# A change to a kernel

A Trainium2 kernel in raw Bass for eight cores. Each change is traced through the code before it is run; then its result is given, and at the end why.

## The inputs

From the reference program:

~~~python
kernel_name = 'mk_prb_d1_jaxref_r8_ec6bf3'
_drawn_inputs = setup_inputs
def setup_inputs(seed: int=0):
    np.random.seed(seed)
    _w = jnp.asarray
    def _L0_attn_setup():
        import jax, jax.numpy as jnp
        import numpy as np
        import math
        EMB = 128
        HEADS = 16
        B, S = (2, 256)
        key = jax.random.key(seed)
        k_x, k_wq, k_bq, k_wu, k_bu = jax.random.split(key, 5)
        lim = 1.0 / math.sqrt(EMB)
        x = jax.random.normal(k_x, (B, S, EMB), dtype=jnp.float32)
        wq = jax.random.uniform(k_wq, (EMB, EMB), jnp.float32, -lim, lim)
        bq = jax.random.uniform(k_bq, (EMB,), jnp.float32, -lim, lim)
        wu = jax.random.uniform(k_wu, (EMB, EMB), jnp.float32, -lim, lim)
        bu = jax.random.uniform(k_bu, (EMB,), jnp.float32, -lim, lim)
        return {'x': x, 'wq': wq, 'bq': bq, 'wu': wu, 'bu': bu}
    _L0_attn_in = _L0_attn_setup()
    def _L0_ffn_setup():
        import jax, jax.numpy as jnp
        import numpy as np
        D_IN, D_HID = (128, 512)
        def _ternary(key, shape):
            return jax.random.randint(key, shape, -1, 2).astype(jnp.float32)
        def _tlin(x, w, s):
            return jnp.einsum('bsi,oi->bso', x, w) * s
        key = jax.random.key(seed)
        ks = jax.random.split(key, 12)
        inv = lambda fan: 1.0 / np.sqrt(fan).astype(np.float32)
        return {'x': jax.random.normal(ks[0], (4, 256, D_IN), dtype=jnp.float32), 'w1_w': _ternary(ks[1], (D_HID, D_IN)), 'w1_s': jax.random.uniform(ks[2], (D_HID,), dtype=jnp.float32) * inv(D_IN), 'w2_w': _ternary(ks[3], (D_HID, D_IN)), 'w2_s': jax.random.uniform(ks[4], (D_HID,), dtype=jnp.float32) * inv(D_IN), 'h1_w': _ternary(ks[5], (D_HID, D_HID)), 'h1_s': jax.random.uniform(ks[6], (D_HID,), dtype=jnp.float32) * inv(D_HID), 'h2_w': _ternary(ks[7], (D_HID, D_HID)), 'h2_s': jax.random.uniform(ks[8], (D_HID,), dtype=jnp.float32) * inv(D_HID), 'w3_w': _ternary(ks[9], (D_IN, D_HID)), 'w3_s': jax.random.uniform(ks[10], (D_IN,), dtype=jnp.float32) * inv(D_HID)}
    _L0_ffn_in = _L0_ffn_setup()
    _d = {'L0_attn_x': _L0_attn_in['x'], 'L0_attn_wq': _L0_attn_in['wq'], 'L0_attn_bq': _L0_attn_in['bq'], 'L0_attn_wu': _L0_attn_in['wu'], 'L0_attn_bu': _L0_attn_in['bu'], 'L0_ffn_w1_w': _L0_ffn_in['w1_w'], 'L0_ffn_w1_s': _L0_ffn_in['w1_s'], 'L0_ffn_w2_w': _L0_ffn_in['w2_w'], 'L0_ffn_w2_s': _L0_ffn_in['w2_s'], 'L0_ffn_h1_w': _L0_ffn_in['h1_w'], 'L0_ffn_h1_s': _L0_ffn_in['h1_s'], 'L0_ffn_h2_w': _L0_ffn_in['h2_w'], 'L0_ffn_h2_s': _L0_ffn_in['h2_s'], 'L0_ffn_w3_w': _L0_ffn_in['w3_w'], 'L0_ffn_w3_s': _L0_ffn_in['w3_s']}
    _x0 = _d['L0_attn_x']
    _d['L0_attn_x'] = jax.random.normal(jax.random.fold_in(jax.random.key(seed), 1), (32, 256, 128), dtype=_x0.dtype)
    del _x0
    return _d
def setup_inputs(seed=0):
    import zlib
    import numpy as np
    out = dict(_drawn_inputs(seed))
    spreads = {}
    factors = {}
    for name, (base, spread) in spreads.items():
        noise = np.random.default_rng([zlib.crc32(name.encode()), seed]).standard_normal(out[name].shape)
        drawn = base * np.exp(spread * noise) if base else spread * noise
        out[name] = jnp.asarray(drawn.astype(out[name].dtype))
    for name, factor in factors.items():
        out[name] = (out[name] * factor).astype(out[name].dtype)
    return out
~~~

## The kernel

This version passes the check below. Parts that the changes do not touch are left out, as marked.

~~~python
from contextlib import ExitStack
import numpy as np
import concourse.bass as bass
from concourse import mybir
from concourse.alu_op_type import AluOpType as ALU
F32 = mybir.dt.float32
F32R = mybir.dt.float32r
I32 = mybir.dt.int32
I16 = mybir.dt.int16
ACT = mybir.ActivationFunctionType
AX = mybir.AxisListType
CORES = 8
BATCH, SEQ, EMB, HID = 32, 256, 128, 512
TOKENS = BATCH * SEQ // CORES
P = 128
HEADS = 16
HD = EMB // HEADS
NJ = EMB // HD
POS = SEQ
BLOCK_TOK = SEQ // NJ
EPS = 1e-5
SCORE_SCALE = 1.0 / float(np.sqrt(EMB))
TT = 512
TILES = TOKENS // TT
SUB = TT // P
SUBS = TOKENS // P
KB = HID // P
QUAD = 32
QUADS = P // QUAD
HALVES = QUAD // BLOCK_TOK
PARTS = QUAD // HD
CHUNKS = POS // P
GROUPS = SUBS * HALVES
PAIRS = NJ // CHUNKS
PAIR = CHUNKS * HD
UP = 0
# ... lines 37 to 39 left out
WCOLS = W3 + KB * P
SECTIONS = (UP, H1), (H1, H2), (H2, W3), (W3, WCOLS)
LOADS = (UP, UP + 2 * P), (UP + 2 * P, UP + 4 * P), (UP + 4 * P, H1), (H1, H2), (H2, W3), (W3, WCOLS)
UP_LOAD = 0, 1, 2, 2
SCALES, BIAS_U = 0, 4 * KB + 1
IDENT = BIAS_U + 1
SMALL_A = IDENT + P
WQ = SMALL_A
BIAS_Q = WQ + P
WU = BIAS_Q + P
SMALL = WU + P
LARGEST_EXPONENT = 60.0
E_RING = 3
UNITS = TILES * KB
UP_SLOTS = 3
SCORE_SLOTS = 3
WARM_UPS = 12
RING = 4
STORES = (0, 2), (2, 4), (4, 6), (6, 7), (7, 8)
def fast(nc, io, mem, sem, general):
    bank = mem["bank"]
# ... lines 61 to 64 left out
    q_full, v_flat, probs = mem["q_full"], mem["v_flat"], mem["probs"]
# ... lines 66 to 74 left out
    def keys(s):
        return moved_slots[s % RING][:, 0].rearrange("p (h c n) -> p h c n", h=HALVES, c=CHUNKS)
    def queries(s):
        return moved_slots[s % RING][:, 1].rearrange("p (h n) -> p h n", h=HALVES)
    def up_slot(k):
        return bank[:, 2 * (k % UP_SLOTS):2 * (k % UP_SLOTS) + 2]
    def hidden_bank(n):
        return bank[:, (4 + n) % 6]
    def score_slot(i):
        first = 2 * ((i + 1) % SCORE_SLOTS)
        return bank[:, first:first + 2]
    def sub_bank(s):
        return bank[:, 6 + s % 2]
    def weighted(s, h, c, g):
        return v_aug[:, s, g * HALVES + h].rearrange("p (v b) -> p b v", b=CHUNKS)[:, c]
    def flip_area(s):
        return sub_bank(s)[:, P:2 * P]
    def project_area(s):
        if s >= SUBS - 3:
            return bank[:, s - (SUBS - 3), 0:P]
        return sub_bank(s)[:, 2 * P:3 * P]
    with nc.Block() as block:
        @block.sync
        def _(sp):
            x = io["x"].rearrange("p (u s e) -> u p s e", u=TILES, s=SUB)
            def load_raw(n):
                first, end = LOADS[n]
                sp.dma_start(raw[:, first:end], io["weights"][:, first:end]).then_inc(sem[f"raw_loaded{n}"], 16)
            def move_turned(s):
                sp.wait_ge(sem["turned"], (CHUNKS + 1) * (s + 1))
                if s < 2:
                    sp.wait_ge(sem["up_done"], UNITS)
                elif s < RING:
                    sp.wait_ge(sem["hidden_done"], 2 * UNITS)
                else:
                    sp.wait_ge(sem["scores_done"], 2 * HALVES * (s - RING + 1))
                sp.dma_start(moved_slots[s % RING].bitcast(F32), turned[:, s % 2]).then_inc(sem[f"moved{s % RING}"], 16)
            def move_values(u):
                sp.wait_ge(sem["v_spread"], CHUNKS * (u + 1))
                if u == 0:
                    sp.wait_ge(sem["gated_high_done"], UNITS - 2)
                    sp.wait_ge(sem["gated_low_done"], UNITS - 2)
                    sp.wait_ge(sem["gated_low_pool"], 2)
                for n in range(P // BLOCK_TOK):
                    sp.dma_start(v_aug[:, u * SUB:(u + 1) * SUB, n, 0:PAIR], v_flat[n * BLOCK_TOK:(n + 1) * BLOCK_TOK, u].rearrange("t m s e -> t (m s) e")
                                 ).then_inc(sem[f"v_moved{u}"], 16)
            def store(first, end):
                if end > SUBS - 2:
                    sp.wait_ge(sem["tail_added"], end - (SUBS - 2))
                else:
                    sp.wait_ge(sem["attention_added"], end)
                sp.dma_start(io["out"][:, first * P:end * P], y_sum[:, first * P:end * P]).then_inc(sem["y_stored"], 16)
            sp.dma_start(x_nat[:, 0], x[0]).then_inc(sem["x_loaded0"], 16)
            sp.dma_start(mem["small"][:, 0:SMALL_A], io["small"][:, 0:SMALL_A]).then_inc(sem["small_a_loaded"], 16)
            sp.dma_start(x_nat[:, 1], x[1]).then_inc(sem["x_loaded1"], 16)
            load_raw(0)
            load_raw(1)
            load_raw(2)
            sp.wait_ge(sem["x_loaded0"], 16)
            load_raw(3)
            sp.dma_start(mem["small"][:, SMALL_A:SMALL], io["small"][:, SMALL_A:SMALL]).then_inc(sem["small_b_loaded"], 16)
            sp.dma_start(y_sum[:], io["xT"]).then_inc(sem["xT_loaded"], 16)
            load_raw(4)
            load_raw(5)
            for u in range(TILES):
                move_values(u)
            for s in range(SUBS):
                move_turned(s)
            for first, end in STORES:
                store(first, end)
            general["sync"](sp)
        @block.gpsimd
        def _(pool):
            pool.memset(mem["minus_half"][:], -0.5).then_inc(sem["const_set"], 1)
            pool.wait_ge(sem["const_set"], 1)
            def power(u):
                pool.wait_ge(sem["var_ready"], u + 1)
                nc.gpsimd.tensor_tensor(mem["rstd"][:, u], mem["var_eps"][:, u], mem["minus_half"][:], ALU.pow).then_inc(sem["rstd_ready"], 1)
            def round_up_weights(b):
                pool.wait_ge(sem[f"raw_loaded{UP_LOAD[b]}"], 16)
                at = UP + 2 * b * P
                nc.gpsimd.tensor_copy(w_hi[:, at:at + 2 * P], raw[:, at:at + 2 * P]).then_inc(sem["up_rounded"], 1)
            def round_weights(n):
                first, end = SECTIONS[n]
                pool.wait_ge(sem[f"raw_loaded{n + 2}"], 16)
                for at in range(first, end, HID):
                    if n == 1 and at == first + 3 * HID:
                        gated_high(1)
                        gated_low(1)
                    nc.gpsimd.tensor_copy(w_hi[:, at:at + HID], raw[:, at:at + HID]).then_inc(sem["w_rounded"], 1)
            def square_norms(u):
                pool.wait_ge(sem["q_added"], u + 1)
                q = q_full[:, u].rearrange("p s e -> p (s e)")
                nc.gpsimd.tensor_tensor(q_square[:, u], q, q, ALU.mult).then_inc(sem["squared"], 1)
                heads = q_square[:, u].rearrange("p (n d) -> p n d", d=HD)
                for step, half in enumerate((HD // 2, HD // 4, HD // 8)):
                    pool.wait_ge(sem["squared"], 4 * u + step + 1)
                    to = heads[:, :, 0:half] if half > 1 else mem["norms"][:, u * SUB * NJ:(u + 1) * SUB * NJ].unsqueeze(2)
                    nc.gpsimd.tensor_tensor(to, heads[:, :, 0:half], heads[:, :, half:2 * half], ALU.add).then_inc(sem["squared"], 1)
            def q_low(u):
                pool.wait_ge(sem["q_high_done"], u + 1)
                parts = q_parts[:, u].rearrange("p s j c d -> p (s j) c d")
                nc.gpsimd.tensor_tensor(parts[:, :, 1], q_full[:, u].rearrange("p s (j d) -> p (s j) d", d=HD), parts[:, :, 0].bitcast(F32),
                                        ALU.subtract).then_inc(sem["q_low_done"], 1)
            def gated_high(k):
                pool.wait_ge(sem["gated"], k + 1)
                nc.gpsimd.tensor_copy(up_hi[:, k // KB, k % KB], hf[:, k]).then_inc(sem["gated_high_pool"], 1)
            def gated_low(k):
                pool.wait_ge(sem["gated_high_pool"], k + 1)
                high, low = up_hi[:, k // KB, k % KB], up_lo[:, k // KB, k % KB]
                nc.gpsimd.tensor_tensor(low, hf[:, k], high.bitcast(F32), ALU.subtract).then_inc(sem["gated_low_pool"], 1)
            def set_ones():
                pool.wait_ge(sem["gated_high_done"], UNITS - 2)
                pool.wait_ge(sem["gated_low_done"], UNITS - 2)
                pool.wait_ge(sem["gated_low_pool"], 2)
                pool.memset(v_aug[:, :, :, PAIR:], 1.0).then_inc(sem["ones_set"], 1)
            power(0)
            round_up_weights(0)
            power(1)
            round_up_weights(2)
            round_up_weights(3)
            gated_high(0)
            gated_low(0)
            round_weights(1)
            round_weights(2)
            q_low(0)
            square_norms(0)
            q_low(1)
            square_norms(1)
            round_weights(3)
            set_ones()
            general["gpsimd"](pool)
        @block.vector
        def _(dve):
            dve.memset(mid_lo[:, 0, 0].bitcast(F32), 0.0).then_inc(sem["zeros_set"], 1)
            dve.memset(mem["ones_row"][:], 1.0).then_inc(sem["ones_ready"], 1)
            def statistics(u):
                dve.wait_ge(sem[f"x_loaded{u}"], 16)
                for s in range(SUB):
                    nc.vector.bn_stats(out=mem["stats"][:, u, s], in_=x_nat[:, u, s]).then_inc(sem["stats_done"], 1)
            def variance(u):
                dve.wait_ge(sem["stats_done"], SUB * (u + 1))
                for s in range(SUB):
                    nc.vector.bn_aggr(out=mem["moments"][:, u, s], in_=mem["stats"][:, u, s]).then_inc(sem["moments_done"], 1)
                dve.wait_ge(sem["moments_done"], SUB * (u + 1))
                nc.vector.tensor_scalar(mem["var_eps"][:, u], mem["moments"][:, u, :, 1], EPS, None, ALU.add).then_inc(sem["var_ready"], 1)
            def centre(s):
                dve.wait_ge(sem["moments_done"], s + 1)
                nc.vector.tensor_scalar(xn_nat[:, 0, s], x_nat[:, 0, s], mem["moments"][:, 0, s, 0:1], None, ALU.subtract).then_inc(sem["centred"], 1)
            def scale(s):
                dve.wait_ge(sem["rstd_ready"], 1)
                dve.wait_ge(sem["centred"], s + 1)
                nc.vector.tensor_scalar(xn_nat[:, 0, s], xn_nat[:, 0, s], mem["rstd"][:, 0, s:s + 1], None, ALU.mult).then_inc(sem["scaled"], 1)
            def normalise(u):
                dve.wait_ge(sem["moments_done"], SUB * (u + 1))
                dve.wait_ge(sem["rstd_ready"], u + 1)
                for s in range(SUB):
                    nc.vector.tensor_scalar(xn_nat[:, u, s], x_nat[:, u, s], mem["moments"][:, u, s, 0:1], mem["rstd"][:, u, s:s + 1],
                                            ALU.subtract, ALU.mult).then_inc(sem["normed"], 1)
            def xn_low(u):
                dve.wait_ge(sem["transposed"], u + 1)
                dve.wait_ge(sem["xn_hi_done"], u + 1)
                nc.vector.tensor_tensor(xn_lo[:, u], sub_bank(u), xn_hi[:, u].bitcast(F32), ALU.subtract).then_inc(sem["xn_lo_done"], 1)
            def add_bias_q(u):
                dve.wait_ge(sem["q_product"], u + 1)
                nc.vector.tensor_tensor(q_full[:, u], sub_bank(u).rearrange("p (s e) -> p s e", s=SUB),
                                        mem["bias_q"].unsqueeze(1).broadcast_to([P, SUB, P]), ALU.add).then_inc(sem["q_added"], 1)
            def gate(k):
                u, b = divmod(k, KB)
                dve.wait_ge(sem["silu_done"], k + 1)
                nc.vector.scalar_tensor_tensor(out=hf[:, k], in0=up_slot(k)[:, 1], scalar=scales[:, KB + b:KB + b + 1],
                                               in1=silu_out[:, k % UP_SLOTS], op0=ALU.mult, op1=ALU.mult).then_inc(sem["gated"], 1)
            def gated_low(k):
                dve.wait_ge(sem["gated_high_done"], k - 1)
                high, low = up_hi[:, k // KB, k % KB], up_lo[:, k // KB, k % KB]
                nc.vector.tensor_tensor(low, hf[:, k], high.bitcast(F32), ALU.subtract).then_inc(sem["gated_low_done"], 1)
# ... lines 251 to 260 left out
            def judge_weights(n):
                first, end = SECTIONS[n]
                dve.wait_ge(sem[f"raw_loaded{n + 2}"], 16)
                if n == 0:
                    dve.wait_ge(sem["raw_loaded0"], 16)
                    dve.wait_ge(sem["raw_loaded1"], 16)
                low_halves = raw[:, first:end].bitcast(I16).rearrange("p (w two) -> p w two", two=2)[:, :, 0]
                nc.vector.tensor_reduce(out=mem["low_bits"][:, n:n + 1], in_=low_halves, axis=AX.X, op=ALU.max, apply_absolute_value=True
                                        ).then_inc(sem["weights_judged"], 1)
            def worst_low_bits():
                dve.wait_ge(sem["weights_judged"], len(SECTIONS))
                nc.vector.tensor_reduce(out=mem["largest"][:, 1:2], in_=mem["low_bits"][:], axis=AX.X, op=ALU.max).then_inc(sem["worst_ready"], 1)
            def largest_norms():
                dve.wait_ge(sem["squared"], 4 * TILES)
                nc.vector.tensor_reduce(out=mem["largest"][:, 0:1], in_=mem["norms"][:], axis=AX.X, op=ALU.max).then_inc(sem["largest_done"], 1)
            def peak_score():
                dve.wait_ge(sem["largest_flipped"], 1)
                nc.vector.tensor_reduce(out=mem["peak"][:, 0:1], in_=flip_area(0)[0:1], axis=AX.X, op=ALU.max).then_inc(sem["peak_done"], 1)
            def shift():
                dve.wait_ge(sem["peak_spread"], 1)
                nc.vector.tensor_scalar(mem["shift"][:], project_area(0)[:, 0:1], -SCORE_SCALE, None, ALU.mult).then_inc(sem["shift_ready"], 1)
            def raise_flag():
                parts = mem["flag_parts"]
                dve.wait_ge(sem["worst_flipped"], 1)
                dve.wait_ge(sem["peak_done"], 1)
                nc.vector.tensor_reduce(out=mem["peak"][:, 1:2], in_=flip_area(1)[0:1], axis=AX.X, op=ALU.max).then_inc(sem["flag_steps"], 1)
                nc.vector.tensor_scalar(parts[:, 0:1], mem["peak"][:, 0:1], LARGEST_EXPONENT / SCORE_SCALE, None, ALU.is_le).then_inc(sem["flag_steps"], 1)
                dve.wait_ge(sem["flag_steps"], 2)
                nc.vector.scalar_tensor_tensor(out=parts[:, 1:2], in0=mem["peak"][:, 1:2], scalar=0.0, in1=parts[:, 0:1],
                                               op0=ALU.not_equal, op1=ALU.subtract).then_inc(sem["flag_steps"], 1)
                dve.wait_ge(sem["flag_steps"], 3)
                nc.vector.tensor_scalar(mem["flag"][:], parts[:, 1:2], -1.0, None, ALU.not_equal).then_inc(sem["flag_ready"], 1)
            def turn(s):
                src = q_parts[:, s // SUB, s % SUB].bitcast(F32)
                dve.wait_ge(sem["q_low_done"], s // SUB + 1)
                if s < 2:
                    dve.wait_ge(sem["transposed"], TILES)
                else:
                    dve.wait_ge(sem[f"moved{(s - 2) % RING}"], 16 * ((s - 2) // RING + 1))
                for c in range(CHUNKS):
                    nc.vector.transpose(turned[:, s % 2, 0].rearrange("p (h c t m) -> p c m h t", h=HALVES, c=CHUNKS, m=PAIRS)[:, c],
                                        src.rearrange("p (m b) c d -> p b m (c d)", b=CHUNKS)[:, c].unsqueeze(2).broadcast_to([P, PAIRS, 2, 2 * HD])).then_inc(sem["turned"], 1)
                nc.vector.transpose(turned[:, s % 2, 1].rearrange("p (h j t) -> p j h t", h=HALVES, j=NJ),
                                    src.unsqueeze(3).broadcast_to([P, NJ, 2, 2, HD])).then_inc(sem["turned"], 1)
            def turn_outputs(s):
                dve.wait_ge(sem["pv_done"], HALVES * (s + 1))
                nc.vector.transpose(o_tok[:, s % 2], sub_bank(s)).then_inc(sem["o_turned"], 1)
                by_head = o_tok[:, s % 2].rearrange("p (j v) -> p j v", v=QUAD)
                dve.wait_ge(sem["o_turned"], s + 1)
                nc.vector.reciprocal(o_inv[:, s % 2], by_head[:, :, HD]).then_inc(sem["o_inverted"], 1)
                dve.wait_ge(sem["o_inverted"], s + 1)
                if s >= 2:
                    dve.wait_ge(sem["o_flipped"], s - 1)
                nc.vector.tensor_tensor(o_nat[:, s % 2].rearrange("p (j d) -> p j d", d=HD), by_head[:, :, 0:HD],
                                        o_inv[:, s % 2].unsqueeze(2).broadcast_to([P, NJ, HD]), ALU.mult).then_inc(sem["o_normed"], 1)
            def features_out(s):
                dve.wait_ge(sem["o_flipped"], s + 1)
                if s >= 2:
                    dve.wait_ge(sem["projected"], s - 1)
                nc.vector.tensor_copy(o_feat[:, 0, (s % 2) * P:(s % 2 + 1) * P], flip_area(s)).then_inc(sem["o_copied"], 1)
            def add_attention(s):
                dve.wait_ge(sem["projected"], s + 1)
                dve.wait_ge(sem["ff_added"], s // SUB + 1)
                to = y_sum[:, s * P:(s + 1) * P]
                nc.vector.scalar_tensor_tensor(out=to, in0=project_area(s), scalar=mem["bias_u"], in1=to, op0=ALU.add, op1=ALU.add
                                               ).then_inc(sem["attention_added"], 1)
            def add_feed_forward(u):
                dve.wait_ge(sem["down_done"], u + 1)
                dve.wait_ge(sem["xT_loaded"], 16)
                to = y_sum[:, u * TT:(u + 1) * TT]
                nc.vector.scalar_tensor_tensor(out=to, in0=sub_bank(u), scalar=scales[:, 4 * KB:4 * KB + 1], in1=to, op0=ALU.mult, op1=ALU.add
                                               ).then_inc(sem["ff_added"], 1)
# ... lines 333 to 369 left out
                    judge_weights(2)
                    worst_low_bits()
                if n == 11:
                    peak_score()
                if n == 13:
                    shift()
                if n == 14:
                    raise_flag()
                hidden_low(n)
            turn(2)
            add_feed_forward(0)
            turn(3)
            add_feed_forward(1)
            for s in range(SUBS - 2):
                turn_outputs(s)
                if s == SUBS - 3:
                    ahead = dve.mark_branch_hint_location()
                    flag = general["flagged"](dve)
                features_out(s)
                if s + RING < SUBS:
                    turn(s + RING)
                add_attention(s)
            turn_outputs(SUBS - 2)
            turn_outputs(SUBS - 1)
            general["vector"](dve, flag, ahead)
        @block.scalar
        def _(act):
            def load_table(function):
                nc.scalar.activation(mem["table_row"][:], mem["ones_row"][0:1, 0:1], function).then_inc(sem["tables_loaded"], 1)
            def spread_values(u):
                act.wait_ge(sem["q_added"], u + 1)
                for c in range(CHUNKS):
                    nc.scalar.activation(v_flat[:, u].rearrange("p m s (d c) -> p c m s d", c=CHUNKS)[:, c], q_full[:, u].rearrange("p s (m c d) -> p c m s d", m=PAIRS, c=CHUNKS)[:, c],
                                         ACT.Identity).then_inc(sem["v_spread"], 1)
            def scale(s):
                act.wait_ge(sem["rstd_ready"], 1)
                act.wait_ge(sem["centred"], s + 1)
                nc.scalar.activation(xn_nat[:, 0, s], xn_nat[:, 0, s], ACT.Identity, scale=mem["rstd"][:, 0, s:s + 1]).then_inc(sem["scaled_act"], 1)
            def round_up_weights(b):
                act.wait_ge(sem[f"raw_loaded{UP_LOAD[b]}"], 16)
                at = UP + 2 * b * P
                nc.scalar.activation(w_hi[:, at:at + 2 * P], raw[:, at:at + 2 * P], ACT.Identity).then_inc(sem["up_rounded_act"], 1)
            def xn_high(u):
                act.wait_ge(sem["transposed"], u + 1)
                nc.scalar.activation(xn_hi[:, u], sub_bank(u), ACT.Identity).then_inc(sem["xn_hi_done"], 1)
            def xn_whole(u):
                act.wait_ge(sem["xn_lo_done"], u + 1)
                nc.scalar.activation(xn_full[:, u], sub_bank(u), ACT.Identity).then_inc(sem["xn_full_done"], 1)
            def silu(k):
                act.wait_ge(sem["up_done"], k + 1)
                if k >= UP_SLOTS:
                    act.wait_ge(sem["gated"], k - UP_SLOTS + 1)
                nc.scalar.activation(silu_out[:, k % UP_SLOTS], up_slot(k)[:, 0], ACT.Silu, scale=scales[:, k % KB:k % KB + 1]).then_inc(sem["silu_done"], 1)
            def gated_high(k):
                act.wait_ge(sem["gated"], k + 1)
                nc.scalar.activation(up_hi[:, k // KB, k % KB], hf[:, k], ACT.Identity).then_inc(sem["gated_high_done"], 1)
            def q_high(u):
                act.wait_ge(sem["q_added"], u + 1)
                nc.scalar.activation(q_parts[:, u].rearrange("p s j c d -> p (s j) c d")[:, :, 0], q_full[:, u].rearrange("p s (j d) -> p (s j) d", d=HD),
                                     ACT.Identity).then_inc(sem["q_high_done"], 1)
            def gelu(n):
                layer, k = divmod(n, UNITS)
                b = k % KB
                act.wait_ge(sem["hidden_done"], n + 1)
                nc.scalar.activation(hidden_bank(n), hidden_bank(n), ACT.Gelu, scale=scales[:, (2 + layer) * KB + b:(2 + layer) * KB + b + 1]
                                     ).then_inc(sem["gelu_done"], 1)
            def hidden_high(n):
                layer, k = divmod(n, UNITS)
                act.wait_ge(sem["gelu_done"], n + 1)
                if layer == 1:
                    act.wait_ge(sem["hidden_done"], UNITS)
                nc.scalar.activation(hidden_out[layer][0][:, k // KB, k % KB], hidden_bank(n), ACT.Identity).then_inc(sem["high_done"], 1)
            def exponents(n, half):
                act.wait_ge(sem["scores_done"], 2 * n + half + 1)
                if n == 0 and half == 0:
                    act.wait_ge(sem["shift_ready"], 1)
                if n >= E_RING and half == 0:
                    act.wait_ge(sem["pv_done"], n - E_RING + 1)
                nc.scalar.activation(probs[:, n % E_RING, half].rearrange("p g m -> p (g m)"), score_slot(2 * n + half).rearrange("p g n -> p (g n)"),
                                     ACT.Exp, bias=mem["shift"][:, 0:1], scale=SCORE_SCALE).then_inc(sem["exp_done"], 1)
            def last_features(s):
                act.wait_ge(sem["o_flipped"], s + 1)
                act.wait_ge(sem["projected"], s - 1)
                nc.scalar.activation(o_feat[:, 0, (s % 2) * P:(s % 2 + 1) * P], flip_area(s), ACT.Identity).then_inc(sem["tail_copied"], 1)
            def last_sums(s):
                act.wait_ge(sem["projected"], s + 1)
                nc.scalar.activation(y_sum[:, s * P:(s + 1) * P], project_area(s), ACT.Identity, bias=mem["bias_u"]).then_inc(sem["tail_added"], 1)
            def last_blocks():
                for s in (SUBS - 2, SUBS - 1):
                    last_features(s)
                    last_sums(s)
            act.wait_ge(sem["ones_ready"], 1)
            load_table(ACT.Silu)
            for s in range(SUB // 2, SUB):
                scale(s)
            xn_high(0)
            round_up_weights(1)
            for k in range(UNITS):
                silu(k)
                if k == 1:
                    xn_high(1)
                if KB <= k < 2 + KB:
                    gated_high(k - 2)
            act.wait_ge(sem["tables_loaded"], 1)
            load_table(ACT.Gelu)
            for k in range(KB, UNITS):
# ... lines 476 to 478 left out
                gelu(n)
                if n < 2 * UNITS - 1:
                    hidden_high(n)
                if n == 0:
                    xn_whole(1)
                if n == 3:
                    q_high(0)
                if n == 4:
                    q_high(1)
                if n == 5:
                    spread_values(0)
                if n == 6:
                    spread_values(1)
            act.wait_ge(sem["tables_loaded"], 2)
            load_table(ACT.Exp)
            for n in range(GROUPS):
                for half in range(2):
                    exponents(n, half)
            general["scalar"](act, last_blocks)
        @block.tensor
        def _(pe):
            def warm_up(times, to):
                for _ in range(times):
                    nc.tensor.matmul(to, zeros[:, 0:P], zeros, start=True, stop=True)
            def flip_inputs(u):
                for s in range(SUB) if u else (0, 2, 1, 3):
                    if u:
                        pe.wait_ge(sem["normed"], s + 1)
                    elif s < SUB // 2:
                        pe.wait_ge(sem["scaled"], s + 1)
                    else:
                        pe.wait_ge(sem["scaled_act"], s - SUB // 2 + 1)
                    last = nc.tensor.transpose(sub_bank(u)[:, s * P:(s + 1) * P], xn_nat[:, u, s], mem["ident"])
                last.then_inc(sem["transposed"], 1)
            def q_product(u):
                if u == 0:
                    pe.wait_ge(sem["small_b_loaded"], 16)
                pe.wait_ge(sem["xn_full_done"], u + 1)
                pe.wait_ge(sem["xn_hi_done"], u + 1)
                pe.wait_ge(sem["xn_lo_done"], u + 1)
                for s in range(SUB):
                    last = nc.tensor.matmul(sub_bank(u)[:, s * P:(s + 1) * P], xn_full[:, u, s * P:(s + 1) * P], mem["wq"], start=True, stop=True)
                last.then_inc(sem["q_product"], 1)
            def up(k):
                u, b = divmod(k, KB)
# ... lines 524 to 531 left out
                for n, a in enumerate((xn_hi, xn_lo)):
                    if b == 0 and n == 1:
                        pe.wait_ge(sem["xn_lo_done"], u + 1)
                    for half in range(2):
                        at = UP + (2 * b + half) * P
                        last = nc.tensor.matmul(up_slot(k)[:, half], w_hi[:, at:at + P], a[:, u], start=(n == 0), stop=(n == 1))
                last.then_inc(sem["up_done"], 1)
            def hidden(n):
                layer, k = divmod(n, UNITS)
# ... lines 541 to 547 left out
                for i in range(KB):
# ... lines 549 to 557 left out
                    for part, h in enumerate((high, low)):
                        last = nc.tensor.matmul(hidden_bank(n), w_hi[:, at + i * HID:at + i * HID + P], h[:, u, i], start=(i == 0 and part == 0),
                                                stop=(i == KB - 1 and part == 1))
                last.then_inc(sem["hidden_done"], 1)
            def down(u):
                if u == 0:
                    pe.wait_ge(sem["w_rounded"], 2 * KB + 1)
                    pe.wait_ge(sem["shift_ready"], 1)
                else:
                    pe.wait_ge(sem["flag_ready"], 1)
                for i in range(KB):
                    pe.wait_ge(sem["low_done"], UNITS + u * KB + i + 1)
                    for part, h in enumerate((up_hi, up_lo)):
                        last = nc.tensor.matmul(sub_bank(u), w_hi[:, W3 + i * P:W3 + (i + 1) * P], h[:, u, i], start=(i == 0 and part == 0),
                                                stop=(i == KB - 1 and part == 1))
                last.then_inc(sem["down_done"], 1)
            def flip_largest():
                pe.wait_ge(sem["largest_done"], 1)
                pe.wait_ge(sem["q_added"], 1)
                nc.tensor.transpose(flip_area(0)[0:1], mem["largest"][:, 0:1], mem["ident"]).then_inc(sem["largest_flipped"], 1)
            def spread_peak():
                pe.wait_ge(sem["peak_done"], 1)
                pe.wait_ge(sem["ones_ready"], 1)
                nc.tensor.matmul(project_area(0)[:, 0:1], mem["ones_row"][:], mem["peak"][:, 0:1], start=True, stop=True).then_inc(sem["peak_spread"], 1)
            def flip_worst():
                pe.wait_ge(sem["worst_ready"], 1)
                pe.wait_ge(sem["q_added"], 2)
                nc.tensor.transpose(flip_area(1)[0:1], mem["largest"][:, 1:2], mem["ident"]).then_inc(sem["worst_flipped"], 1)
            def scores(n, halves):
                s, h = divmod(n, HALVES)
                if h == 0:
                    pe.wait_ge(sem[f"moved{s % RING}"], 16 * (s // RING + 1))
                last = {}
                for c in range(CHUNKS):
                    for g in range(2 * halves[0], 2 * halves[-1] + 2):
                        rows = slice(g * QUAD, (g + 1) * QUAD)
                        to = score_slot(2 * n + g // 2)[:, g % 2, c * POS:(c + 1) * POS]
                        last = nc.tensor.matmul(to, keys(s)[rows, h, c], queries(s)[rows, h], start=True, stop=True)
                        if c == CHUNKS - 1 and g % 2 == 1:
                            last.then_inc(sem["scores_done"], 1)
            def weighted_values(n):
                s, h = divmod(n, HALVES)
                pe.wait_ge(sem["exp_done"], 2 * n + 2)
                if h == 0:
                    pe.wait_ge(sem[f"v_moved{s // SUB}"], 16 * (P // BLOCK_TOK))
                    if s == 0:
                        pe.wait_ge(sem["ones_set"], 1)
                    if s < 2:
                        pe.wait_ge(sem["ff_added"], s + 1)
                    elif s == SUBS - 1:
                        pe.wait_ge(sem["o_copied"], s - 1)
                    else:
                        pe.wait_ge(sem["attention_added"], s - 1)
                for c in range(CHUNKS):
                    for g in range(QUADS):
                        rows = slice(g * QUAD, (g + 1) * QUAD)
                        out = sub_bank(s)[rows].rearrange("p (j t) -> p j t", j=NJ)[:, :, h * BLOCK_TOK:(h + 1) * BLOCK_TOK]
                        last = nc.tensor.matmul(out, weighted(s, h, c, g), probs[:, n % E_RING, g // 2, g % 2, c * POS:(c + 1) * POS],
                                                start=(c == 0), stop=(c == CHUNKS - 1))
                last.then_inc(sem["pv_done"], 1)
            def flip_outputs(s):
                pe.wait_ge(sem["o_normed"], s + 1)
                nc.tensor.transpose(flip_area(s), o_nat[:, s % 2], mem["ident"]).then_inc(sem["o_flipped"], 1)
            def project(s):
                pe.wait_ge(sem["o_copied"], s + 1)
                if s == SUBS - 3:
                    pe.wait_ge(sem["exp_done"], 2 * GROUPS - 2)
                nc.tensor.matmul(project_area(s), mem["wu"], o_feat[:, 0, (s % 2) * P:(s % 2 + 1) * P], start=True, stop=True).then_inc(sem["projected"], 1)
            def old_sums(s):
                pe.wait_ge(sem["exp_done"], 2 * GROUPS)
                pe.wait_ge(sem["ff_added"], TILES)
                nc.tensor.matmul(project_area(s), mem["ident"], y_sum[:, s * P:(s + 1) * P], start=True, stop=False)
            def project_onto_sums(s):
                pe.wait_ge(sem["tail_copied"], s - (SUBS - 2) + 1)
                nc.tensor.matmul(project_area(s), mem["wu"], o_feat[:, 0, (s % 2) * P:(s % 2 + 1) * P], start=False, stop=True).then_inc(sem["projected"], 1)
            def last_blocks():
                project_onto_sums(SUBS - 2)
                flip_outputs(SUBS - 1)
                project_onto_sums(SUBS - 1)
            pe.wait_ge(sem["zeros_set"], 1)
            warm_up(WARM_UPS, bank[:, 3])
            pe.wait_ge(sem["small_a_loaded"], 16)
            flip_inputs(0)
            warm_up(2, bank[:, 3])
            for k in range(UNITS):
                up(k)
                if k == 1:
                    flip_inputs(1)
            for n in range(2 * UNITS - 1):
                hidden(n)
                if n == 2:
                    q_product(0)
# ... lines 650 to 653 left out
                if n == 12:
                    spread_peak()
                if n == 13:
                    flip_worst()
            pe.wait_ge(sem["low_done"], 12)
            scores(0, (0,))
            hidden(2 * UNITS - 1)
            pe.wait_ge(sem["low_done"], 14)
            scores(0, (1,))
            down(0)
            pe.wait_ge(sem["low_done"], 16)
            scores(1, (0,))
            pe.wait_ge(sem["exp_done"], 1)
            scores(1, (1,))
            down(1)
            for n in range(2, GROUPS):
                s, h = divmod(n, HALVES)
                if n == GROUPS - 2:
                    ahead = pe.mark_branch_hint_location()
                pe.wait_ge(sem["exp_done"], 2 * n - 1)
                scores(n, (0, 1))
                weighted_values(n - 2)
                if h == 0 and s >= 2:
                    flip_outputs(s - 2)
                if h == 1 and 2 <= s < SUBS - 1:
                    project(s - 2)
            project(SUBS - 3)
            weighted_values(GROUPS - 2)
            weighted_values(GROUPS - 1)
            flag = general["flagged"](pe)
            flip_outputs(SUBS - 2)
            old_sums(SUBS - 2)
            old_sums(SUBS - 1)
            general["tensor"](pe, flag, ahead, last_blocks)
def general_programs(nc, io, mem, sem):
    ring, pair, misc = mem["bank"][:, 0:4], mem["bank"][:, 4:6], mem["bank"][:, 6:8]
    xn, scales, y_sum = mem["xn_full"], mem["scales"], mem["y_sum"]
    raw = mem["raw"]
    hidden_a = mem["hf"][:].rearrange("p (u b) t -> p u b t", u=TILES)
    hidden_b = mem["probs"][:, 0:TILES].rearrange("p u i j t -> p u (i j) t")
    gate_out = mem["probs"][:, E_RING - 1, 0, 0]
    heads, values = mem["rows"][:, 0, 0].rearrange("p s e -> p (s e)").rearrange("p (h n) -> p h n", h=HALVES), mem["values"][:]
    row_probs, key_probs = (mem["probs"][:, 0, 0, half].rearrange("p (c k) -> p c k", c=CHUNKS) for half in range(2))
    o_tok, o_inv, o_nat, o_feat = mem["o_tok"][:, 0], mem["o_inv"][:, 0], mem["o_nat"][:, 0], mem["o_feat"][:, 0, 0:P]
    units = [(u, b) for u in range(TILES) for b in range(KB)]
    blocks = [(s, h, g) for s in range(SUBS) for h in range(HALVES) for g in range(QUADS)]
    per_sub = HALVES * QUADS
    hidden_layers = [(layer, u, b) for layer in range(2) for u, b in units]
    def s_(name):
        return sem["general_" + name]
    def flagged(engine):
        engine.wait_ge(sem["flag_ready"], 1)
        return engine.value_load(mem["flag"][0:1, 0:1])
    def sync(sp):
        flag = flagged(sp)
        sp.wait_ge(sem["y_stored"], 16 * len(STORES))
        with sp.If(flag != 0):
            sp.dma_start(y_sum[:], io["xT"]).then_inc(s_("xT_loaded"), 16)
            sp.wait_ge(s_("attention_added"), SUBS)
            sp.dma_start(io["out"], y_sum[:]).then_inc(s_("stored"), 16)
            sp.wait_ge(s_("stored"), 16)
    def gpsimd(pool):
        flag = flagged(pool)
        pool.wait_ge(sem["pv_done"], GROUPS)
        with pool.If(flag != 0):
            pool.memset(values, 1.0).then_inc(s_("ones_set"), 1)
    def tensor(pe, flag, ahead, last_blocks):
        def up(k, u, b):
            if k >= 1:
                pe.wait_ge(s_("gated"), k)
            for half in range(2):
                at = UP + (2 * b + half) * P
                last = nc.tensor.matmul(ring[:, half], raw[:, at:at + P], xn[:, u], start=True, stop=True)
            last.then_inc(s_("up_done"), 1)
        def hidden(n, layer, u, b):
            if n == 0:
                pe.wait_ge(s_("gated"), len(units))
            else:
                pe.wait_ge(s_("gelu_done"), n)
            h, at = ((hidden_a, H1), (hidden_b, H2))[layer]
            for i in range(KB):
                last = nc.tensor.matmul(ring[:, 0], raw[:, at + i * HID + b * P:at + i * HID + (b + 1) * P], h[:, u, i],
                                        start=(i == 0), stop=(i == KB - 1))
            last.then_inc(s_("hidden_done"), 1)
        def down(u):
            pe.wait_ge(s_("gelu_done"), len(hidden_layers))
            for i in range(KB):
                last = nc.tensor.matmul(pair[:, u], raw[:, W3 + i * P:W3 + (i + 1) * P], hidden_a[:, u, i], start=(i == 0), stop=(i == KB - 1))
            last.then_inc(s_("down_done"), 1)
        def one_block(n, s, h, g):
            rows = slice(g * QUAD, g * QUAD + HD)
# ... lines 745 to 748 left out
            for c in range(CHUNKS):
                last = nc.tensor.matmul(ring[:, 2, c * HD:(c + 1) * HD], heads[rows, h, c * P:(c + 1) * P], mem["ident"][rows, rows], start=True, stop=True)
            last.then_inc(s_("v_done"), 1)
            if n >= 1:
                pe.wait_ge(s_("exp_done"), CHUNKS * n)
            for c in range(CHUNKS):
                last = nc.tensor.matmul(ring[:, 0, c * POS:(c + 1) * POS], heads[rows, h, c * P:(c + 1) * P], heads[rows, h], start=True, stop=True)
            last.then_inc(s_("scores_done"), 1)
            pe.wait_ge(s_("exp_done"), CHUNKS * (n + 1))
            if n >= 1:
                pe.wait_ge(s_("probs_out"), n)
            for key in range(CHUNKS):
                for c in range(CHUNKS):
                    at = key * POS + c * P
                    last = nc.tensor.transpose(ring[:, 1, at:at + P], row_probs[:, c, key * P:(key + 1) * P], mem["ident"])
            last.then_inc(s_("flipped"), 1)
            pe.wait_ge(s_("probs_out"), n + 1)
            pe.wait_ge(s_("v_out"), n + 1)
# ... lines 767 to 769 left out
            for key in range(CHUNKS):
                last = nc.tensor.matmul(out, values[:, key], key_probs[:, key], start=(key == 0), stop=(key == CHUNKS - 1))
            last.then_inc(s_("pv_done"), 1)
        def project(s):
            pe.wait_ge(s_("o_normed"), s + 1)
            if s >= 1:
                pe.wait_ge(s_("o_copied"), s)
            nc.tensor.transpose(misc[:, 1, 0:P], o_nat, mem["ident"]).then_inc(s_("o_flipped"), 1)
            pe.wait_ge(s_("o_copied"), s + 1)
            if s >= 1:
                pe.wait_ge(s_("attention_added"), s)
            nc.tensor.matmul(ring[:, 3, 0:P], mem["wu"], o_feat, start=True, stop=True).then_inc(s_("projected"), 1)
        pe.br_eq(flag, 0, on_true="tensor_last", on_false="tensor_general").branch_hint(ahead)
        with nc.body("tensor_general", valid_engines=[pe.engine]):
# ... lines 784 to 799 left out
    def scalar(act, last_blocks):
        flag = flagged(act)
        act.br_eq(flag, 0, on_true="scalar_last", on_false="scalar_general")
        with nc.body("scalar_general", valid_engines=[act.engine]):
            last_blocks()
            for k, (u, b) in enumerate(units):
                act.wait_ge(s_("up_done"), k + 1)
                nc.scalar.activation(gate_out, ring[:, 0], ACT.Silu, scale=scales[:, b:b + 1]).then_inc(s_("silu_done"), 1)
            for n, (layer, u, b) in enumerate(hidden_layers):
                act.wait_ge(s_("hidden_done"), n + 1)
                at = (2 + layer) * KB + b
                nc.scalar.activation((hidden_b, hidden_a)[layer][:, u, b], ring[:, 0], ACT.Gelu, scale=scales[:, at:at + 1]).then_inc(s_("gelu_done"), 1)
            for n in range(len(blocks)):
                act.wait_ge(s_("shift_ready"), n + 1)
# ... lines 814 to 824 left out
        def gate(k, u, b):
            dve.wait_ge(s_("silu_done"), k + 1)
            nc.vector.scalar_tensor_tensor(out=hidden_a[:, u, b], in0=ring[:, 1], scalar=scales[:, KB + b:KB + b + 1], in1=gate_out,
                                           op0=ALU.mult, op1=ALU.mult).then_inc(s_("gated"), 1)
        def add_feed_forward(u):
            dve.wait_ge(s_("down_done"), u + 1)
            dve.wait_ge(s_("xT_loaded"), 16)
            to = y_sum[:, u * TT:(u + 1) * TT]
            nc.vector.scalar_tensor_tensor(out=to, in0=pair[:, u], scalar=scales[:, 4 * KB:4 * KB + 1], in1=to, op0=ALU.mult, op1=ALU.add
                                           ).then_inc(s_("ff_added"), 1)
        def turn_heads(s):
            if s >= 1:
                dve.wait_ge(s_("pv_done"), per_sub * s)
            src = mem["q_full"][:, s // SUB, s % SUB].rearrange("p (j d) -> p j d", d=HD).unsqueeze(2).broadcast_to([P, NJ, PARTS, HD])
            nc.vector.transpose(heads.rearrange("p h (j t) -> p j h t", j=NJ), src).then_inc(s_("heads_turned"), 1)
# ... lines 840 to 863 left out
            nc.vector.tensor_copy(o_feat, misc[:, 1, 0:P]).then_inc(s_("o_copied"), 1)
# ... lines 865 to 869 left out
        dve.br_eq(flag, 0, on_true="vector_end", on_false="vector_general").branch_hint(ahead)
# ... lines 871 to 883 left out
SEMS = ("x_loaded0 x_loaded1 small_a_loaded small_b_loaded raw_loaded0 raw_loaded1 raw_loaded2 raw_loaded3 raw_loaded4 raw_loaded5 xT_loaded y_stored zeros_set tables_loaded const_set "
# ... lines 885 to 889 left out
GENERAL_SEMS = [f"general_{n}" for n in (
    "xT_loaded stored up_done silu_done gated hidden_done gelu_done down_done ff_added heads_turned v_done v_out ones_set scores_done "
    "max_done shift_ready exp_done flipped probs_out pv_done o_turned o_inverted o_normed o_flipped o_copied projected attention_added").split()]
INPUTS = ("x", "xT", "weights", "small")
def build(nc, arrays):
    io = {n: nc.dram_tensor(f"in_{n}", arrays[f"in_{n}"].shape, F32, kind="ExternalInput").ap() for n in INPUTS}
    io["out"] = nc.dram_tensor("out_T", (EMB, TOKENS), F32, kind="ExternalOutput").ap()
    with ExitStack() as keep:
        mem = {}
        def sbuf(stack, name, shape, dtype=F32):
            mem[name] = stack.enter_context(nc.sbuf_tensor(name, shape, dtype))
        def psum(stack, name, shape):
            mem[name] = stack.enter_context(nc.psum_tensor(name, shape, F32))
# ... lines 903 to 907 left out
        for name, first, end in (("scales", SCALES, BIAS_U), ("bias_u", BIAS_U, IDENT), ("ident", IDENT, SMALL_A), ("wq", WQ, BIAS_Q),
                                 ("bias_q", BIAS_Q, WU), ("wu", WU, SMALL)):
            mem[name] = mem["small"][:, first:end]
        sem = {n: keep.enter_context(nc.semaphore(n)) for n in SEMS + GENERAL_SEMS}
# ... lines 912 to 926 left out
def kernel(L0_attn_x, L0_attn_wq, L0_attn_bq, L0_attn_wu, L0_attn_bu, L0_ffn_w1_w, L0_ffn_w1_s, L0_ffn_w2_w, L0_ffn_w2_s,
# ... lines 928 to 930 left out
    def laid(a):
        return np.ascontiguousarray(np.asarray(a))
    def inputs_down(w):
        return np.asarray(w).T.reshape(-1, P, w.shape[0]).transpose(1, 0, 2).reshape(P, -1)
    def columns(v):
        return np.asarray(v).reshape(-1, P).T
# ... lines 937 to 939 left out
    small += [np.eye(P, dtype=np.float32), np.asarray(L0_attn_wq).T, np.tile(np.asarray(L0_attn_bq), (P, 1)), np.asarray(L0_attn_wu).T]
# ... lines 941 to 948 left out
~~~

## The check

Each version is built for the chip and then run in the instruction-level simulator with its race detector on. The run must end, and the outputs must be finite and agree with the reference within bounds. A version can fail by a data race, a semaphore race, a deadlock, NaN or inf, wrong values, a read of memory that it has not written, or a refusal by the build. The simulator fills memory that was never written with NaN and refuses most reads of bytes that still belong to an earlier tile. The race detector takes semaphore waits and drains, with what follows from them, as order. Queue order serves between TensorE's matmuls and transposes, except in the row-tile case below; on another engine it does not order a compute instruction's write after an earlier compute instruction's read, whatever the distance. It also counts as data races, when nothing orders them, two engines on one PSUM bank and 32-partition quadrant, reads included; two matmuls from different row tiles of one tiling mode into one bank and quadrant; and two Pool instructions in which different Q7 cores both read or both write the same 16 partitions, the cores being counted from each operand's start partition. A wait on an engine's compute instruction covers its earlier compute instructions. Most reads of SBUF or PSUM bytes last written under another tensor's name are refused, padding included.

## Change 1, to the kernel above

~~~diff
--- before.py
+++ after.py
@@ -382,14 +382,15 @@
             add_feed_forward(1)
             for s in range(SUBS - 2):
                 turn_outputs(s)
-                if s == SUBS - 3:
-                    ahead = dve.mark_branch_hint_location()
-                    flag = general["flagged"](dve)
                 features_out(s)
                 if s + RING < SUBS:
                     turn(s + RING)
+                if s == SUBS - 3:
+                    turn_outputs(SUBS - 2)
                 add_attention(s)
-            turn_outputs(SUBS - 2)
+            ahead = dve.mark_branch_hint_location()
+            flag = general["flagged"](dve)
+            features_out(SUBS - 2)
             turn_outputs(SUBS - 1)
             general["vector"](dve, flag, ahead)
         @block.scalar
@@ -447,6 +448,13 @@
                     act.wait_ge(sem["pv_done"], n - E_RING + 1)
                 nc.scalar.activation(probs[:, n % E_RING, half].rearrange("p g m -> p (g m)"), score_slot(2 * n + half).rearrange("p g n -> p (g n)"),
                                      ACT.Exp, bias=mem["shift"][:, 0:1], scale=SCORE_SCALE).then_inc(sem["exp_done"], 1)
+            def last_exponents(c):
+                n, first = GROUPS - 1, 2 * ((2 * GROUPS - 1) % SCORE_SLOTS)
+                act.wait_ge(sem["scores_done"], 2 * GROUPS)
+                if c == 0:
+                    act.wait_ge(sem["pv_done"], n - E_RING + 1)
+                nc.scalar.activation(probs[:, n % E_RING].rearrange("p h g m -> p (h g) m")[:, :, c * POS:(c + 1) * POS], bank[:, first:first + QUADS, c * POS:(c + 1) * POS],
+                                     ACT.Exp, bias=mem["shift"][:, 0:1], scale=SCORE_SCALE).then_inc(sem["exp_done"], 1)
             def last_features(s):
                 act.wait_ge(sem["o_flipped"], s + 1)
                 act.wait_ge(sem["projected"], s - 1)
@@ -455,9 +463,9 @@
                 act.wait_ge(sem["projected"], s + 1)
                 nc.scalar.activation(y_sum[:, s * P:(s + 1) * P], project_area(s), ACT.Identity, bias=mem["bias_u"]).then_inc(sem["tail_added"], 1)
             def last_blocks():
-                for s in (SUBS - 2, SUBS - 1):
-                    last_features(s)
-                    last_sums(s)
+                last_sums(SUBS - 2)
+                last_features(SUBS - 1)
+                last_sums(SUBS - 1)
             act.wait_ge(sem["ones_ready"], 1)
             load_table(ACT.Silu)
             for s in range(SUB // 2, SUB):
@@ -491,9 +499,11 @@
                     spread_values(1)
             act.wait_ge(sem["tables_loaded"], 2)
             load_table(ACT.Exp)
-            for n in range(GROUPS):
+            for n in range(GROUPS - 1):
                 for half in range(2):
                     exponents(n, half)
+            for c in range(CHUNKS):
+                last_exponents(c)
             general["scalar"](act, last_blocks)
         @block.tensor
         def _(pe):
@@ -615,6 +625,23 @@
                         last = nc.tensor.matmul(out, weighted(s, h, c, g), probs[:, n % E_RING, g // 2, g % 2, c * POS:(c + 1) * POS],
                                                 start=(c == 0), stop=(c == CHUNKS - 1))
                 last.then_inc(sem["pv_done"], 1)
+            def last_scores():
+                for c in range(CHUNKS):
+                    for g in range(QUADS):
+                        rows = slice(g * QUAD, (g + 1) * QUAD)
+                        to = score_slot(2 * GROUPS - 2 + g // 2)[:, g % 2, c * POS:(c + 1) * POS]
+                        last = nc.tensor.matmul(to, keys(SUBS - 1)[rows, HALVES - 1, c], queries(SUBS - 1)[rows, HALVES - 1], start=True, stop=True)
+                    last.then_inc(sem["scores_done"], 1)
+            def last_values(c):
+                s, h = SUBS - 1, HALVES - 1
+                pe.wait_ge(sem["exp_done"], 2 * GROUPS - 1 + c)
+                for g in range(QUADS):
+                    rows = slice(g * QUAD, (g + 1) * QUAD)
+                    out = sub_bank(s)[rows].rearrange("p (j t) -> p j t", j=NJ)[:, :, h * BLOCK_TOK:(h + 1) * BLOCK_TOK]
+                    last = nc.tensor.matmul(out, weighted(s, h, c, g), probs[:, (GROUPS - 1) % E_RING, g // 2, g % 2, c * POS:(c + 1) * POS],
+                                            start=(c == 0), stop=(c == CHUNKS - 1))
+                if c == CHUNKS - 1:
+                    last.then_inc(sem["pv_done"], 1)
             def flip_outputs(s):
                 pe.wait_ge(sem["o_normed"], s + 1)
                 nc.tensor.transpose(flip_area(s), o_nat[:, s % 2], mem["ident"]).then_inc(sem["o_flipped"], 1)
@@ -624,14 +651,16 @@
                     pe.wait_ge(sem["exp_done"], 2 * GROUPS - 2)
                 nc.tensor.matmul(project_area(s), mem["wu"], o_feat[:, 0, (s % 2) * P:(s % 2 + 1) * P], start=True, stop=True).then_inc(sem["projected"], 1)
             def old_sums(s):
-                pe.wait_ge(sem["exp_done"], 2 * GROUPS)
+                pe.wait_ge(sem["exp_done"], 2 * GROUPS - 2 if s == SUBS - 2 else 2 * GROUPS - 1)
                 pe.wait_ge(sem["ff_added"], TILES)
                 nc.tensor.matmul(project_area(s), mem["ident"], y_sum[:, s * P:(s + 1) * P], start=True, stop=False)
             def project_onto_sums(s):
-                pe.wait_ge(sem["tail_copied"], s - (SUBS - 2) + 1)
+                if s == SUBS - 1:
+                    pe.wait_ge(sem["tail_copied"], 1)
+                else:
+                    pe.wait_ge(sem["o_copied"], s + 1)
                 nc.tensor.matmul(project_area(s), mem["wu"], o_feat[:, 0, (s % 2) * P:(s % 2 + 1) * P], start=False, stop=True).then_inc(sem["projected"], 1)
             def last_blocks():
-                project_onto_sums(SUBS - 2)
                 flip_outputs(SUBS - 1)
                 project_onto_sums(SUBS - 1)
             pe.wait_ge(sem["zeros_set"], 1)
@@ -666,7 +695,7 @@
             pe.wait_ge(sem["exp_done"], 1)
             scores(1, (1,))
             down(1)
-            for n in range(2, GROUPS):
+            for n in range(2, GROUPS - 1):
                 s, h = divmod(n, HALVES)
                 if n == GROUPS - 2:
                     ahead = pe.mark_branch_hint_location()
@@ -677,12 +706,17 @@
                     flip_outputs(s - 2)
                 if h == 1 and 2 <= s < SUBS - 1:
                     project(s - 2)
+            weighted_values(GROUPS - 3)
+            pe.wait_ge(sem["exp_done"], 2 * GROUPS - 3)
+            last_scores()
             project(SUBS - 3)
             weighted_values(GROUPS - 2)
-            weighted_values(GROUPS - 1)
+            flip_outputs(SUBS - 2)
+            last_values(0)
+            old_sums(SUBS - 2)
             flag = general["flagged"](pe)
-            flip_outputs(SUBS - 2)
-            old_sums(SUBS - 2)
+            last_values(1)
+            project_onto_sums(SUBS - 2)
             old_sums(SUBS - 1)
             general["tensor"](pe, flag, ahead, last_blocks)
 def general_programs(nc, io, mem, sem):
~~~

### Trace

1. The diff, hunk by hunk.
- DVE loop: `turn_outputs(SUBS - 2)` moves ahead of `add_attention(5)`; the flag load moves after the loop; `features_out(6)` is added. Touches o_tok/o_inv/o_nat slot 0, o_feat slot 0, bank 6.
- ACT `last_exponents(c)`: reads four banks, writes probs slot 15 % 3, increments `exp_done`.
- ACT `last_blocks`: drops `last_features(6)`, so `tail_copied` ends at 1.
- ACT loop: 15 groups of `exponents`, then two `last_exponents`.
- PE `last_scores`, `last_values`: group 15 split by key chunk; `scores_done`, `pv_done`.
- PE `old_sums`: waits become 30 and 31. `project_onto_sums`: waits on `o_copied` or `tail_copied`.
- PE order: loop stops at n = 14, and the tail is reordered.

2. Constants: SUBS 8, HALVES 2, GROUPS 16, CHUNKS 2, POS 256, QUADS 4. `score_slot(i)` starts at bank 2*((i+1)%3): i = 27 gives 2,3; 28 gives 4,5; 29 gives 0,1; 30 gives 2,3; 31 gives 4,5. In `last_exponents`, 31 % 3 = 1, so first = 2 and the read covers banks 2..5.

3. Do the banks match the probs halves? `last_scores` puts g = 0,1 in slot 30 (banks 2,3) and g = 2,3 in slot 31 (banks 4,5). `"p h g m -> p (h g) m"` gives four rows of 512, and row k pairs with bank 2+k. Both sides have shape [128, 4, 256]. `last_values` reads `[g // 2, g % 2, c * POS:(c + 1) * POS]`, the same bytes. ScalarE may read PSUM fp32, and 1024 elements are within the 4K free size that the Trainium skill gives in "ScalarE: Activation LUTs". The mapping holds.

4. Can `last_scores` overwrite unread scores? Banks 2,3 were last read by exponent 28 (i = 27), banks 4,5 by exponent 29 (i = 28). The line `pe.wait_ge(sem["exp_done"], 2 * GROUPS - 3)` waits for 29. Each g has its own bank, so different row tiles never meet in one bank; the two chunks of one g share a row tile and queue order. The removed moved-wait for h = 0 still runs in `scores(14, ...)`, where `moved3` reaches 32.

5. Can ACT read while PE still writes a bank? `scores_done` is 30 after n = 14; the two chunk increments give 31 and 32. Both `last_exponents` wait for 32, so neither meets a PE write. `move_turned` needs at most 16. No mismatch.

6. Probs slot 0: `pv_done` wait is 15-3+1 = 13, which is `weighted_values(12)`, the last reader of slot 12 % 3 = 0. The c = 1 write comes behind the same sequencer wait. `last_values(0)` waits for 31 and reads columns 0..255, while ACT may be writing 256..511. These are disjoint bytes of SBUF, where no bank rule applies. `last_values(1)` waits for 32, the final total 30+2.

7. Accumulation in bank 7: `weighted_values(14)` finishes h = 0 with stop; `last_values(0)` starts h = 1 per quadrant, clearing only bits over finished data, as the Trainium skill says in "PSUM — Partial Sum Buffer". Between the two chunks comes `old_sums(6)`, which starts in bank 1. Thus bank 7's bits survive and c = 1 adds. In bank 1, between `old_sums(6)` and `project_onto_sums(6)` only bank 7 is written. Bank 2 sees `old_sums(7)`, then flip 7 in bank 7, then its projection. All groups survive.

8. Is `old_sums(7)` too early? It waits for 31, but `last_exponents(1)` still reads bank 2 until 32. This looks like a PE write against an ACT read. In the new order `last_values(1)` stands before it, with wait 2*16-1+1 = 32 on the same PE sequencer. That wait closes the collision. `old_sums(6)` in bank 1 waits for 30, the last read of slot 29 (banks 0,1); `project(5)` in bank 0 also waits for 30.

9. DVE `turn_outputs(6)`: waits `pv_done` 14, i.e. `weighted_values(13)`, which PE now issues before `project(5)`. That needs `exp_done` 28 only, already met for n = 14's scores. Does the transpose overwrite o_tok slot 0 still being read for s = 4? PE passed `flip_outputs(4)` at n = 12, with `o_normed` 5, before `pv_done` 14, so the reads are ordered; the same covers o_inv. o_nat slot 0 waits `o_flipped` 5, flip 4. For s = 7, `pv_done` 16 follows flip 5 with `o_normed` 6, and `o_flipped` 6 is waited on.

10. Bank 6: `flip_outputs(6)` waits `o_normed` 7, behind DVE's transpose read. `features_out(6)` waits `o_flipped` 7 and `projected` 5; o_feat slot 0 was read by `project(4)`, the fifth projection. No fast-path PE write to bank 6 follows. In bank 7, `weighted_values(14)` waits `o_copied` 6, covering `features_out(5)`. `add_attention(5)` reads bank 0, which PE no longer writes on this path.

11. Cycle test over the tail. PE: scores 14, values 12, flip 5, values 13, last scores, project 5 (needs `o_copied` 6), values 14, flip 6 (needs `o_normed` 7). DVE: features 5 gives 6, turn outputs 6 gives 7, add attention 5 needs `projected` 6, features 6 needs flip 6. PE then reaches `project_onto_sums(6)` with `o_copied` 7. DVE's `turn_outputs(7)` needs `pv_done` 15+1 = 16, incremented before that projection. Each wait points backwards, so there is no cycle.

12. ACT tail: `last_sums(6)` needs `projected` 7, supplied before the branch. `last_features(7)` needs `o_flipped` 8 and `projected` 6, which covers `project(5)` on o_feat slot 1. `tail_copied` reaches 1 and PE asks for 1. `last_sums` writes y_sum after the PE reads in `old_sums`, earlier on PE than the counted projections. The stores need `attention_added` 6, then `tail_added` 1 and 2: same totals.

13. Flag and branch: `n == GROUPS - 2` is 14, still inside `range(2, 15)`, so PE's `ahead` is defined; DVE defines `ahead` and `flag` after the loop. The general bodies are partly left out and any wait there on `tail_copied` is unseen; nothing rests on them.

14. Forecast: no printed line yields a failure. The riskiest new access is the bank 2 write in `old_sums(7)`, whose own wait is one short, and it is closed by the 32 wait in `last_values(1)`. The concurrent probs chunks are disjoint. A pass is expected, with the unseen general path as the residual doubt.

Verdict before the run: it passes the check (chance of passing: 88 in 100).

### Result

The version passed the check. It also gave the right result on a Trainium2 chip.

## Why change 1 passed

A near version failed with a data race:

~~~text
PsumBankConflict: PSUM bank conflict (core 0): PE WRITE(bank) and the earlier PE WRITE(bank) both use PSUM bank 2, partitions 0-31, and nothing orders them: the earlier instruction is PE instruction #453 and engine PE is only synchronized with PE instructions through #433. PSUM collision: two Tensor Engine matmuls from different row tiles (stationary operands at SBUF partitions 0 and 64, tiling mode 32x128) write the same PSUM bank quadrant (partitions 0-127 and 0-127) without ordering. The PE array runs different row tiles of one tiling mode concurrently; on trn2 this is NRT error 1004 (PSUM_COLLISION) at 4 or more fp32 columns per matmul and silently wrong sums at 1-2 columns.
[cut]
~~~

From that version to this one (the hunks that bear on the fault; one other is left out):

~~~diff
--- before.py
+++ after.py
@@ -449,4 +449,11 @@
                 nc.scalar.activation(probs[:, n % E_RING, half].rearrange("p g m -> p (g m)"), score_slot(2 * n + half).rearrange("p g n -> p (g n)"),
                                      ACT.Exp, bias=mem["shift"][:, 0:1], scale=SCORE_SCALE).then_inc(sem["exp_done"], 1)
+            def last_exponents(c):
+                n, first = GROUPS - 1, 2 * ((2 * GROUPS - 1) % SCORE_SLOTS)
+                act.wait_ge(sem["scores_done"], 2 * GROUPS)
+                if c == 0:
+                    act.wait_ge(sem["pv_done"], n - E_RING + 1)
+                nc.scalar.activation(probs[:, n % E_RING].rearrange("p h g m -> p (h g) m")[:, :, c * POS:(c + 1) * POS], bank[:, first:first + QUADS, c * POS:(c + 1) * POS],
+                                     ACT.Exp, bias=mem["shift"][:, 0:1], scale=SCORE_SCALE).then_inc(sem["exp_done"], 1)
             def last_features(s):
                 act.wait_ge(sem["o_flipped"], s + 1)
@@ -621,5 +630,5 @@
                     for g in range(QUADS):
                         rows = slice(g * QUAD, (g + 1) * QUAD)
-                        to = score_slot(2 * GROUPS - 2 + c)[:, g % 2, g // 2 * POS:(g // 2 + 1) * POS]
+                        to = score_slot(2 * GROUPS - 2 + g // 2)[:, g % 2, c * POS:(c + 1) * POS]
                         last = nc.tensor.matmul(to, keys(SUBS - 1)[rows, HALVES - 1, c], queries(SUBS - 1)[rows, HALVES - 1], start=True, stop=True)
                     last.then_inc(sem["scores_done"], 1)
@@ -630,5 +639,5 @@
                     rows = slice(g * QUAD, (g + 1) * QUAD)
                     out = sub_bank(s)[rows].rearrange("p (j t) -> p j t", j=NJ)[:, :, h * BLOCK_TOK:(h + 1) * BLOCK_TOK]
-                    last = nc.tensor.matmul(out, weighted(s, h, c, g), probs[:, (GROUPS - 1) % E_RING, c, g % 2, g // 2 * POS:(g // 2 + 1) * POS],
+                    last = nc.tensor.matmul(out, weighted(s, h, c, g), probs[:, (GROUPS - 1) % E_RING, g // 2, g % 2, c * POS:(c + 1) * POS],
                                             start=(c == 0), stop=(c == CHUNKS - 1))
                 if c == CHUNKS - 1:
~~~

The likeliest place to break was `last_scores`. It loops key chunk outside and row group inside, and its four matmuls per chunk come from row tiles at partitions 0, 32, 64 and 96 with no wait between them. The line `to = score_slot(2 * GROUPS - 2 + g // 2)[:, g % 2, c * POS:(c + 1) * POS]` sends g = 0, 1, 2, 3 to banks 2, 3, 4, 5. The two chunks of one bank therefore share a row tile, and TensorE queue order suffices.

The near version used `score_slot(2 * GROUPS - 2 + c)[:, g % 2, g // 2 * POS:(g // 2 + 1) * POS]`. At c = 0, g = 0 and g = 2 both fell in bank 2, in different column halves. The message names exactly bank 2 and stationary operands at partitions 0 and 64.

The deciding rule stands in the message and in the Trainium skill's "PSUM — Partial Sum Buffer": different row tiles of one tiling mode may not write one bank and quadrant unordered. Disjoint columns do not help.

Regrouping the banks makes each chunk span all four, so `last_exponents` reads `bank[:, first:first + QUADS, c * POS:(c + 1) * POS]` after `scores_done` reaches 32, and `last_values` reads the matching probs bytes.

The trace in hindsight. The forecast was right. Step 4 decided it: "Each g has its own bank, so different row tiles never meet in one bank", which is what the near version violated. Step 3 confirmed the readers' mapping.

Step 9 is false in one place: it says `exp_done` 28 was "already met for n = 14's scores". The loop's wait there is 2 * 14 - 1 = 27; 28 is waited for by `weighted_values(13)` itself. The conclusion stands, since ACT supplies 28 without needing anything later.

The pass settles the checker's view of `old_sums(SUBS - 1)`, covered by the wait for 32 in step 8, and of the tail's cycle test. Step 13 noted left-out general bodies and rested nothing on them.

To carry over. When row-tiled matmuls are reordered or their PSUM outputs regrouped, list for each bank which row tiles write it between waits; two different row tiles of one tiling mode in one bank and quadrant, unordered, conflict even on disjoint columns.
